# A change to a kernel

A Trainium2 kernel in raw Bass. Each change is traced through the code before it is run; then its result is given, and at the end why.

## The inputs

The reference program's inputs, by name, type and shape:

~~~text
x: float32 [3125, 64]
src: int32 [53125]
dst: int32 [53125]
edge_attr_64: float32 [53125, 64]
L0_gnn_W: float32 [64, 64]
L1_gnn_W_msg: float32 [2, 192, 128]
L1_gnn_b_msg: float32 [2, 128]
L1_gnn_W_ih: float32 [2, 128, 192]
L1_gnn_W_hh: float32 [2, 64, 192]
L1_gnn_b_ih: float32 [2, 192]
L1_gnn_b_hh: float32 [2, 192]
~~~

## The kernel

This version passes the check below. Parts that the changes do not touch are left out, as marked.

~~~python
from contextlib import ExitStack
import concourse.bass as bass
from concourse import mybir
N, H, E = 3125, 64, 53125
P = 125
NB = N // P
EC = E // P
GD, WIN = 5, 128
NG = N // GD
SD, SC = 25, 4
NS = N // SD
SWIN = SC * 128
XMAX2 = float(2 ** 30)
LO = 2048.0
EPS = 1e-5
TILE = 4 * P
NT = 7
UNITS = 3 + (NG + 3) // 4
ITS = 15
KW = 126
def blocks_of(t):
    return range(4 * t, min(4 * t + 4, NB))
class Chain:
    def __init__(self, eng, sem):
        self.eng, self.sem, self.n = eng, sem, 0
    def add(self, ins):
        self.n += 1
        ins.then_inc(self.sem, 1)
    def wait(self):
        self.eng.wait_ge(self.sem, self.n)
    def done(self, ins):
        self.add(ins)
        self.wait()
def build(nc, x, src, dst, e, w0, w_msg, b_msg, w_ih, w_hh, b_ih, b_hh, out):
    f32, f16, bf16, i32 = mybir.dt.float32, mybir.dt.float16, mybir.dt.bfloat16, mybir.dt.int32
    ALU, ACT = mybir.AluOpType, mybir.ActivationFunctionType
    ctx = ExitStack()
    with ctx:
        def sb(name, shape, dt=f32):
            return ctx.enter_context(nc.sbuf_tensor(name, shape, dt))
        def sem(name):
            return ctx.enter_context(nc.semaphore(name))
        big = sb("big", [128, (NB * N + 1) // 2])
        HE = sb("HE", [128, N])
        rdeg = sb("rdeg", [128, N])
        X0 = sb("X0", [128, NB, H])
        work = sb("work", [128, 7400])
        ident = sb("ident", [128, 128])
        onesb = sb("onesb", [128, 128], bf16)
        loscale = sb("loscale", [128, 1])
        eps_col = sb("eps_col", [128, 1])
        w0t = sb("w0t", [128, H])
# ... lines 53 to 57 left out
        def carve(base):
            at = [0]
            def take(n, dt=f32):
                words = n if dt in (f32, i32) else (n + 1) // 2
                piece = base[:, at[0]:at[0] + words]
                at[0] += words
                assert at[0] <= base.shape[1], at[0]
                return piece if dt == f32 else piece.bitcast(dt)[:, 0:n]
            return take
        take = carve(work)
        iota_k = take(128, bf16)
        iota_d = take(SD)
        lo2 = take(2 * NG, bf16).rearrange("p (g t) -> p g t", t=2)
        hi2 = take(2 * NG, bf16).rearrange("p (g t) -> p g t", t=2)
        ecode = take(SC * NS).rearrange("p (s c) -> p s c", c=SC)
        one_lo = [take(10 * 128, bf16).rearrange("p (g k) -> p g k", g=10) for _ in range(2)]
        one_hi = [take(10 * KW, bf16).rearrange("p (g k) -> p g k", g=10) for _ in range(2)]
# ... lines 75 to 77 left out
        take = carve(work)
        parts = [take(NB * 2 * H, f16).rearrange("p (b f) -> p b f", b=NB) for _ in range(2)]
        H1 = take(NB * H).rearrange("p (b f) -> p b f", b=NB)
        agg = [take(TILE) for _ in range(2)]
        rz = take(4 * 2 * H).rearrange("p (b f) -> p b f", b=4)
        cand = take(4 * H).rearrange("p (b f) -> p b f", b=4)
        rest = take(4 * H).rearrange("p (b f) -> p b f", b=4)
        bst = take(6 * 4).rearrange("p (b s) -> p b s", b=4)
        mv = take(2 * NB).rearrange("p (b s) -> p b s", b=NB)
        rstd = take(NB)
        take = carve(big)
        dst_i = take(EC + 1, i32)
        src_i = take(EC, i32)
        dst_f, src_f = take(EC + 1), take(EC)
        q5, hi_f, tmp_f, key = take(EC), take(EC), take(EC), take(EC)
        ones = take(128)
        thr = take(6)
        gbase = take(NG)
        sbase = take(NS)
# ... lines 97 to 132 left out
        PS = ctx.enter_context(nc.psum_tensor("PS", [128, 8, 512], f32))
        def bank(b, cols=512, rows=128, n=1):
            return PS[0:rows, b, 0:cols] if n == 1 else PS[0:rows, b:b + n, 0:cols]
        one_eb = one_e.bitcast(bf16).rearrange("p s c (d t) -> p s c d t", t=2)
        W_LOADS = 16 * (2 + 2 * (4 + 2 * 3))
        key_dram = nc.dram_tensor("key_scratch", [E], f32).ap()
        h_dram = nc.dram_tensor("h_scratch", [N, H], f32).ap()
# ... lines 140 to 142 left out
        consts = sem("consts")
# ... lines 144 to 148 left out
        stats_ready, stats_sum, flag_ready = sem("stats_ready"), sem("stats_sum"), sem("flag_ready")
        wt_ready, wt_copied, wp_ready, w_done = sem("wt_ready"), sem("wt_copied"), sem("wp_ready"), sem("w_done")
        dve_c, act_c, pool_c = sem("dve_c"), sem("act_c"), sem("pool_c")
# ... lines 152 to 154 left out
        esum_ready, esum_free = sem("esum_ready"), sem("esum_free")
        e_in = [sem(f"e_in{i}") for i in range(8)]
        e_used = sem("e_used")
        estart_ready = sem("estart_ready")
        build_c = sem("build_c")
        parts_ready = sem("parts_ready")
        sweep_ready, agg_ready = sem("sweep_ready"), sem("agg_ready")
        gates_ready, gates_free = sem("gates_ready"), sem("gates_free")
        var_ready, std_ready = sem("var_ready"), sem("std_ready")
        rz_ready, cand_ready, tanh_ready = sem("rz_ready"), sem("cand_ready"), sem("tanh_ready")
        h_ready, rest_ready, rest_used = sem("h_ready"), sem("rest_ready"), sem("rest_used")
        ht_ready, he_ready = sem("ht_ready"), sem("he_ready")
        idx_ok, estage_in = sem("idx_ok"), sem("estage_in")
        cand_used, w0t_ready = sem("cand_used"), sem("w0t_ready")
        y_ready, out_done = sem("y_ready"), sem("out_done")
        gen_c, stage_in, gone_ready, gused = sem("gen_c"), sem("stage_in"), sem("gone_ready"), sem("gused")
# ... lines 171 to 174 left out
        def _(sp):
            sp.dma_start(dst_i[0:P, 0:EC], dst.rearrange("(p c) -> p c", c=EC)).then_inc(dst_in, 16)
            sp.wait_ge(consts, 1)
            sp.dma_start(dst_i[0:P - 1, EC:EC + 1], dst[EC:E].rearrange("(p c) -> p c", c=EC)[:, 0:1],
                         allow_slow_non_contiguous=True).then_inc(dst_in, 16)
            sp.dma_start(src_i[0:P, :], src.rearrange("(p c) -> p c", c=EC)).then_inc(src_in, 16)
            sp.dma_start(X0[0:P, :, :], x.rearrange("(b p) f -> p b f", p=P)).then_inc(x_in, 16)
            sp.wait_ge(key_ready, 1)
            sp.dma_start(key_dram.rearrange("(p c) -> p c", c=EC), key[0:P, :]).then_inc(key_out, 16)
            def load_window(s, slot):
                at = sp.value_load(estart_i[0:1, bass.ds(s, 1)], min_val=0, max_val=E - SWIN)
                sp.dma_start(ering[:, slot, :, :],
                             e[bass.ds(at, SWIN), :].rearrange("(p c) f -> p c f", c=SC)).then_inc(e_in[slot], 16)
            def usual():
                sp.wait_ge(estart_ready, 1)
                for s in range(8):
                    load_window(s, s)
                with sp.Fori(1, ITS) as it:
                    for s in range(8):
                        sp.wait_ge(e_used, it * 8 + (s - 7))
                        load_window(it * 8 + s, s)
                for s in range(5):
                    sp.wait_ge(e_used, ITS * 8 + s - 7)
                    load_window(ITS * 8 + s, s)
            def general():
                sp.wait_ge(gz_ready, 2)
                e3 = e.rearrange("(p c) f -> p c f", c=EC)
                with sp.Fori(0, EC) as c:
                    sp.wait_ge(gused, c + (EC + 1))
                    sp.dma_start(stage[0:P, H:2 * H], e3[:, bass.ds(c, 1), :].rearrange("p c f -> p (c f)")
                                 ).then_inc(estage_in, 16)
                for r, hbuf in ((1, X0), (2, H1)):
                    sp.wait_ge(h_ready, NT * r)
                    sp.dma_start(h_dram3, hbuf[0:P, :, :]).then_inc(hstore, 16)
                    sp.wait_ge(hstore, 16 * r)
            sp.wait_ge(flag_ready, 1)
            bad_inputs = sp.value_load(flag[0:1, 0:1], min_val=0, max_val=5)
            with sp.If(bad_inputs == 0):
                usual()
            with sp.Else():
                general()
            sp.wait_ge(y_ready, 1)
            sp.dma_start(out3, H1[0:P, :, :]).then_inc(out_done, 16)
            sp.wait_ge(out_done, 16)
        @block.gpsimd
        def _(pool):
            pool.memset(dst_i[:, EC:EC + 1], N).then_inc(consts, 1)
            pool.memset(ones, 1.0).then_inc(consts, 1)
            pool.memset(onesb[:, :], 1.0).then_inc(consts, 1)
            pool.memset(ident[:, :], 0.0).then_inc(pool_c, 1)
            pool.wait_ge(pool_c, 1)
            pool.affine_select(out=ident[:, :], in_=ident[:, :], compare_op=ALU.not_equal, fill=1.0, base=0,
                               pattern=[[-1, 128]], channel_multiplier=1).then_inc(consts, 1)
            pool.iota(thr[:, 0:5], pattern=[[GD * P, 5]], base=0, channel_multiplier=GD,
                      allow_small_or_imprecise_dtypes=True).then_inc(consts, 1)
            pool.iota(thr[:, 5:6], pattern=[[0, 1]], base=0, channel_multiplier=SD,
                      allow_small_or_imprecise_dtypes=True).then_inc(consts, 1)
            pool.memset(stats, 0.0).then_inc(consts, 1)
            pool.memset(loscale[0:H, :], 1.0).then_inc(consts, 1)
            pool.wait_ge(consts, 8)
            pool.memset(loscale[H:128, :], 1.0 / LO).then_inc(consts, 1)
            pool.wait_ge(consts, 9)
            pool.memset(eps_col[:, :], EPS).then_inc(consts, 1)
            pool.iota(iota_k, pattern=[[1, 128]], base=0, channel_multiplier=0,
                      allow_small_or_imprecise_dtypes=True).then_inc(consts, 1)
            pool.iota(iota_d, pattern=[[1, SD]], base=0, channel_multiplier=0,
                      allow_small_or_imprecise_dtypes=True).then_inc(consts, 1)
            for j, total in enumerate((E, E, N, E - N, N * H)):
                pool.memset(bad[0:1, j:j + 1], float(total)).then_inc(consts, 1)
            pool.wait_ge(rows_ready, 1)
            dst_rows = dst.rearrange("(r c) -> r c", c=EC)
# ... lines 246 to 249 left out
            pool.iota(gbase, pattern=[[P, NG]], base=0, channel_multiplier=0,
                      allow_small_or_imprecise_dtypes=True).then_inc(consts, 1)
            pool.iota(sbase, pattern=[[SD, NS]], base=0, channel_multiplier=0,
                      allow_small_or_imprecise_dtypes=True).then_inc(consts, 1)
# ... lines 254 to 263 left out
            def general():
                pool.iota(iota_n, pattern=[[1, N]], base=0, channel_multiplier=0,
                          allow_small_or_imprecise_dtypes=True).then_inc(gz_ready, 1)
                pool.memset(zero_st, 0.0).then_inc(pass_zeroed, 1)
                pool.memset(stage, 1.0).then_inc(pass_zeroed, 1)
                pool.wait_ge(gused, EC + 1)
                pool.memset(stage[:, 0:H], 0.0).then_inc(gz_ready, 1)
                pool.wait_ge(gused, 2 * EC + 1)
                pool.memset(stage[:, H:2 * H], 0.0).then_inc(gz_ready, 1)
                for r in range(3):
                    if r:
                        pool.wait_ge(hstore, 16 * r)
                    table = x if r == 0 else h_dram
                    with pool.Fori(0, EC) as c:
                        pool.wait_ge(gused, c + ((2 + r) * EC + 1))
                        pool.tensor_copy(idx_now[0:P, :], src_i[0:P, bass.ds(c, 1)]).then_inc(idx_set, 1)
                        pool.wait_ge(idx_set, c + (r * EC + 1))
                        pool.sem_inc(idx_ok, 1)
                        pool.indirect_dma_start(out=stage[0:P, 0:H], out_offset=None, in_=table,
                                                in_offset=bass.IndirectOffsetOnAxis(ap=idx_now[0:P, 0:1], axis=0)
                                                ).then_inc(stage_in, 16)
            pool.wait_ge(flag_ready, 1)
            bad_inputs = pool.value_load(flag[0:1, 0:1], min_val=0, max_val=5)
            with pool.If(bad_inputs == 0):
                pool.wait_ge(flag_ready, 1)
            with pool.Else():
                general()
        @block.vector
        def _(dve):
            ch = Chain(dve, dve_c)
            v = nc.vector
            MAGIC = 12582912.0
            dve.wait_ge(dst_in, 32)
            ch.done(v.tensor_copy(dst_f[0:P, :], dst_i[0:P, :]))
            dve.wait_ge(consts, 17)
            v.tensor_scalar(diag[0:P, 0:P], ident[0:P, 0:P], dst_f[0:P, 0:1], None, ALU.mult).then_inc(first_diag, 1)
            ch.done(v.tensor_scalar(q5[0:P, :], dst_f[0:P, 0:EC], 0.2, -0.4, ALU.mult, ALU.add))
            ch.done(v.tensor_scalar(q5[0:P, :], q5[0:P, :], MAGIC, -MAGIC, ALU.add, ALU.add))
# ... lines 302 to 339 left out
            dve.wait_ge(win_t, 1)
            ch.done(v.tensor_copy(key_i[:, 0:500], bank(0, 500)))
            ch.done(v.tensor_copy(key_i[:, 500:NG], bank(1, NG - 500)))
            dve.wait_ge(consts, 19)
            ch.done(v.tensor_scalar(lo_i, key_i, 127, None, ALU.bitwise_and))
            ch.done(v.tensor_scalar(hi_i, key_i, 7, None, ALU.logical_shift_right))
            v.tensor_copy(lo2, lo_i.unsqueeze(2).to_broadcast([128, NG, 2]))
# ... lines 347 to 385 left out
            def build_step(it, ng, ns):
                dve.wait_ge(esum_ready, it + 1)
                for k in range(0, ns, 4):
                    m = min(4, ns - k)
                    v.tensor_tensor(one_e[:, k:k + m, :, :],
                                    ecode[:, bass.ds(it * 8 + k, m), :].unsqueeze(3).to_broadcast([128, m, SC, SD]),
                                    iota_d.unsqueeze(1).unsqueeze(1).to_broadcast([128, m, SC, SD]),
                                    ALU.is_equal).then_inc(onee_ready, 1)
                for h in range((ng + 9) // 10):
                    m = min(10, ng - 10 * h)
                    dve.wait_ge(unit_ready, it * 10 + (1, 3, 6, 8)[h])
                    for two, codes, w in ((one_lo[h % 2], lo2, 128), (one_hi[h % 2], hi2, KW)):
                        v.tensor_tensor(
                            two[:, 0:m, :].rearrange("p g (k t) -> p g k t", t=2),
                            codes[:, bass.ds(it * 40 + 10 * h, m), :].unsqueeze(2).to_broadcast([128, m, w // 2, 2]),
                            iota_k[:, 0:w].rearrange("p (k t) -> p k t", t=2).unsqueeze(1).to_broadcast([128, m, w // 2, 2]),
                            ALU.is_equal).then_inc(one_ready, 1)
                cols = bass.ds(it * 200, ns * SD)
                dve.wait_ge(esum_ready, it + 2)
                v.reciprocal(rdeg[:, cols], bank(6, ns * SD)).then_inc(build_c, 1)
                dve.wait_ge(build_c, it + 1)
                v.tensor_tensor(HE[H:128, cols], PS[H:128, 5, 0:ns * SD], rdeg[H:128, cols], ALU.mult
                                ).then_inc(esum_free, 1)
            def mean(T, t, gen):
                w = len(blocks_of(t)) * P
                if T >= 2:
                    dve.wait_ge(gates_ready, T - 1)
                if gen:
                    from_ = sums[:, TILE * t:TILE * t + w]
                else:
                    dve.wait_ge(sweep_ready, T + 1)
                    from_ = bank(T % 2, w)
                v.tensor_tensor(agg[T % 2][:, 0:w], from_, rdeg[:, TILE * t:TILE * t + w], ALU.mult
                                ).then_inc(agg_ready, 1)
            def moments(y, t):
                for i, b in enumerate(blocks_of(t)):
                    ch.add(v.bn_stats(bst[0:P, i, :], y[0:P, b, :]))
                ch.wait()
                for i, b in enumerate(blocks_of(t)):
                    ch.add(v.bn_aggr(mv[0:P, b, :], bst[0:P, i, :]))
                ch.wait()
            def normalize(y, blks):
                for b in blks:
                    ch.add(v.tensor_scalar(y[0:P, b, :], y[0:P, b, :], mv[0:P, b, 0:1], rstd[0:P, b:b + 1],
                                           ALU.subtract, ALU.mult))
                ch.wait()
            def hand_over(T, h, t, gen):
                blks = blocks_of(t)
                sl = slice(blks[0], blks[-1] + 1)
                if gen:
                    dve.sem_inc(h_ready, 1)
                    return
                p = parts[(T // NT + 1) % 2]
                v.tensor_copy(p[0:P, sl, 0:H], h[0:P, sl, :]).then_inc(h_ready, 1)
                dve.wait_ge(h_ready, T + 1)
                if T >= 1:
                    dve.wait_ge(rest_used, T)
                v.tensor_tensor(rest[0:P, 0:len(blks), :], h[0:P, sl, :], p[0:P, sl, 0:H], ALU.subtract
                                ).then_inc(rest_ready, 1)
            def gcn(t, gen):
                T, blks = t, blocks_of(t)
                n, sl = len(blks), slice(blks[0], blks[-1] + 1)
                mean(T, t, gen)
                dve.wait_ge(gates_ready, T + 1)
                ins = v.tensor_tensor(X0[0:P, sl, :], X0[0:P, sl, :],
                                      bank(2 + 2 * (T % 2), n * H, P).rearrange("p (b f) -> p b f", f=H), ALU.add)
                ins.then_inc(gates_free, 1)
                dve.wait_ge(gates_free, T + 1)
                moments(X0, t)
                v.tensor_copy(rstd[0:P, sl], mv[0:P, sl, 1]).then_inc(var_ready, 1)
                dve.wait_ge(std_ready, T + 1)
                ch.done(v.reciprocal(rstd[0:P, sl], rstd[0:P, sl]))
                normalize(X0, blks)
                hand_over(T, X0, t, gen)
            def gru(r, t, gen):
                T, blks = NT * (r + 1) + t, blocks_of(t)
                n, sl = len(blks), slice(blks[0], blks[-1] + 1)
                old = X0 if r == 0 else H1
                gates = bank(2 + 2 * (T % 2), 512, P, 2).rearrange("p a (b f) -> p (a b) f", b=2)
                mean(T, t, gen)
                dve.wait_ge(rz_ready, T - NT + 1)
                ch.done(v.tensor_tensor(cand[0:P, 0:n, :], rz[0:P, 0:n, 0:H], gates[:, 0:n, 3 * H:4 * H], ALU.mult))
                v.tensor_tensor(cand[0:P, 0:n, :], cand[0:P, 0:n, :], gates[:, 0:n, 2 * H:3 * H], ALU.add
                                ).then_inc(gates_free, 1)
                dve.wait_ge(tanh_ready, T - NT + 1)
                ch.done(v.tensor_tensor(H1[0:P, sl, :], old[0:P, sl, :], cand[0:P, 0:n, :], ALU.subtract))
                ch.done(v.tensor_tensor(H1[0:P, sl, :], H1[0:P, sl, :], rz[0:P, 0:n, H:2 * H], ALU.mult))
                v.tensor_tensor(H1[0:P, sl, :], H1[0:P, sl, :], cand[0:P, 0:n, :], ALU.add).then_inc(cand_used, 1)
                dve.wait_ge(cand_used, T - NT + 1)
                if r == 0:
                    hand_over(T, H1, t, gen)
                else:
                    ch.done(v.tensor_tensor(H1[0:P, sl, :], H1[0:P, sl, :], X0[0:P, sl, :], ALU.add))
                    moments(H1, t)
            def rounds(gen):
                for t in range(NT):
                    gcn(t, gen)
                for r in range(2):
                    if gen:
                        neg_h(r)
                        general_pass(3 + r)
                    for t in range(NT):
                        gru(r, t, gen)
                v.tensor_copy(rstd[0:P, :], mv[0:P, :, 1]).then_inc(var_ready, 1)
                dve.wait_ge(std_ready, NT + 1)
                ch.done(v.reciprocal(rstd[0:P, :], rstd[0:P, :]))
                normalize(H1, range(NB))
                dve.sem_inc(y_ready, 1)
            def usual():
                dve.sem_inc(esum_free, 1)
                with dve.Fori(0, ITS) as it:
                    build_step(it, 40, 8)
                build_step(ITS, 25, 5)
                dve.wait_ge(unit_ready, UNITS)
                ch.done(v.tensor_copy(parts[0][0:P, :, 0:H], X0[0:P, :, :]))
                ch.done(v.tensor_tensor(H1[0:P, :, :], X0[0:P, :, :], parts[0][0:P, :, 0:H], ALU.subtract))
                v.tensor_scalar(parts[0][0:P, :, H:2 * H], H1[0:P, :, :], LO, None, ALU.mult).then_inc(parts_ready, 1)
                rounds(False)
            def general_pass(q):
                with dve.Fori(0, EC) as c:
                    dve.wait_ge(gused, c + (q * EC + 1))
                    v.tensor_scalar(one_n[0:P, :], iota_n[0:P, :], dst_f[0:P, bass.ds(c, 1)], None, ALU.is_equal
                                    ).then_inc(gone_ready, 1)
                dve.wait_ge(pass_done, q + 1)
                for t in range(NT):
                    w = len(blocks_of(t)) * P
                    ch.add(v.tensor_copy(sums[:, TILE * t:TILE * t + w], bank(t, w)))
                ch.wait()
                dve.sem_inc(sums_ready, 1)
            def neg_h(r):
                dve.wait_ge(he_ready, NT * (r + 1))
                ch.done(v.tensor_tensor(hneg[0:H, :], maskm1[0:H, :], HE[0:H, :], ALU.mult))
                v.tensor_copy(hneg[H:H + 1, :], maskm1[H:H + 1, :]).then_inc(neg_ready, 1)
            def general():
                dve.wait_ge(gz_ready, 1)
                for r in range(2):
                    ch.done(v.tensor_copy(wg_l[r][:, 0:H], wmt[r][:, 0:H]))
                    v.tensor_copy(wg_l[r][:, H:H + 1], bm_in[r]).then_inc(gen_c, 1)
                for r in range(2):
                    dve.wait_ge(gen_c, 3 + r)
                    ch.done(v.tensor_copy(w_gen[r][0:H + 1, 0:3 * H], bank(r, 3 * H, H + 1)))
                    v.memset(w_gen[r][0:H + 1, 3 * H:4 * H], 0.0).then_inc(neg_ready, 1)
                general_pass(0)
                ch.done(v.tensor_scalar(maskm1, sums, 1.0, -1.0, ALU.min, ALU.add))
                ch.done(v.tensor_scalar(sums, sums, 1.0, None, ALU.max))
                ch.done(v.reciprocal(rdeg[:, :], sums))
                general_pass(1)
                ch.done(v.tensor_tensor(HE[H:128, :], sums[H:128, :], rdeg[H:128, :], ALU.mult))
                general_pass(2)
                rounds(True)
# ... lines 536 to 544 left out
        def _(act):
# ... lines 546 to 557 left out
            for r in range(2):
                act.activation(bm3[r], bm_in[r].to_broadcast([128, 3]), ACT.Copy).then_inc(act_c, 1)
                act.wait_ge(wt_ready, r + 1)
                act.activation(wmt[r], bank(6 + r, 4 * H), ACT.Copy).then_inc(wt_copied, 1)
            def unit(it, u, n):
                act.wait_ge(unit_ready, it * 10 + (u + 4))
                act.activation(
                    A3[:, :, bass.ds(it * 200 + 20 * u, n * GD)].rearrange("p s (g d) -> p s g d", g=n),
                    bank(u % 5, n * P).rearrange("p (g s d) -> p s g d", g=n, d=GD), ACT.Copy
                ).then_inc(unit_free, 1)
            def rounds(gen):
                def hand_over(T, t):
                    blks = blocks_of(t)
                    n, w, sl = len(blks), len(blks) * P, slice(blks[0], blks[-1] + 1)
                    if not gen:
                        act.wait_ge(rest_ready, T + 1)
                        a.activation(parts[(T // NT + 1) % 2][0:P, sl, H:2 * H], rest[0:P, 0:n, :], ACT.Copy,
                                     scale=LO).then_inc(rest_used, 1)
                    act.wait_ge(ht_ready, T + 1)
                    a.activation(HE[0:H, TILE * t:TILE * t + w], bank(6, w, H), ACT.Copy).then_inc(he_ready, 1)
                for t in range(NT):
                    blks = blocks_of(t)
                    sl = slice(blks[0], blks[-1] + 1)
                    act.wait_ge(var_ready, t + 1)
                    a.activation(rstd[0:P, sl], rstd[0:P, sl], ACT.Sqrt, bias=eps_col[0:P, 0:1]).then_inc(std_ready, 1)
                    hand_over(t, t)
                for r in range(2):
                    for t in range(NT):
                        T, n = NT * (r + 1) + t, len(blocks_of(t))
                        gates = bank(2 + 2 * (T % 2), 512, P, 2).rearrange("p a (b f) -> p (a b) f", b=2)
                        act.wait_ge(gates_ready, T + 1)
                        if T > NT:
                            act.wait_ge(cand_used, T - NT)
                        a.activation(rz[0:P, 0:n, :], gates[:, 0:n, 0:2 * H], ACT.Sigmoid).then_inc(rz_ready, 1)
                        act.wait_ge(gates_free, T + 1)
                        a.activation(cand[0:P, 0:n, :], cand[0:P, 0:n, :], ACT.Tanh).then_inc(tanh_ready, 1)
                        if r == 0:
                            hand_over(T, t)
                act.wait_ge(var_ready, NT + 1)
                a.activation(rstd[0:P, :], rstd[0:P, :], ACT.Sqrt, bias=eps_col[0:P, 0:1]).then_inc(std_ready, 1)
            def usual():
                act.sem_inc(unit_free, 5)
                with act.Fori(0, ITS) as it:
                    for u in range(10):
                        unit(it, u, 4)
                for u in range(7):
                    unit(ITS, u, 4 if u < 6 else 1)
                rounds(False)
            act.wait_ge(flag_ready, 1)
            bad_inputs = act.value_load(flag[0:1, 0:1], min_val=0, max_val=5)
            with act.If(bad_inputs == 0):
# ... lines 609 to 612 left out
        def _(pe):
# ... lines 614 to 643 left out
            def build_step(it, ng, ns):
                def adjacency(h):
                    m = min(10, ng - 10 * h)
                    pe.wait_ge(one_ready, it * 8 + (2 * h + 2))
                    for i in range(m):
                        g = 10 * h + i
                        u, k = g // 4, g % 4
                        if k == 0:
                            pe.wait_ge(unit_free, it * 10 + (u + 1))
                        ins = mm(bank(u % 5)[:, k * P:k * P + P], one_lo[h % 2][:, i, :], one_hi[h % 2][:, i, 0:P],
                                 start=True, stop=True)
                        if k == 3 or g == ng - 1:
                            ins.then_inc(unit_ready, 1)
                def edge_features(k):
                    m = min(4, ns - k)
                    pe.wait_ge(onee_ready, it * 2 + (k // 4 + 1))
                    for s in range(k, k + m):
                        pe.wait_ge(e_in[s], it * 16 + 16)
                        for c in range(SC):
                            ins = mm(PS[H:128, 5, s * SD:(s + 1) * SD], ering[:, s, c, :], one_e[:, s, c, :],
                                     start=(c == 0), stop=(c == SC - 1))
                        ins.then_inc(e_used, 1)
                halves = (ng + 9) // 10
                pe.wait_ge(esum_free, it + 1)
                adjacency(0)
                edge_features(0)
                adjacency(1)
                edge_features(4)
                for c in range(SC):
                    ins = mm(bank(6, ns * SD).rearrange("p (s d) -> p s d", d=SD), onesb[:, :],
                             one_eb[:, 0:ns, c, :, 1], start=(c == 0), stop=(c == SC - 1))
                ins.then_inc(esum_ready, 1)
                for h in range(2, halves):
                    adjacency(h)
            def sweep(T, t):
                w = len(blocks_of(t)) * P
                if t == 0:
                    if T == 0:
                        pe.wait_ge(parts_ready, 1)
                    else:
                        pe.wait_ge(h_ready, T)
                        pe.wait_ge(rest_used, T)
                if T >= 2:
                    pe.wait_ge(agg_ready, T - 1)
                p = parts[(T // NT) % 2]
                for s in range(NB):
                    ins = mm(bank(T % 2, w), p[0:P, s, :], A3[0:P, s, TILE * t:TILE * t + w],
                             start=(s == 0), stop=(s == NB - 1))
                ins.then_inc(sweep_ready, 1)
            def dense(T, t, gen):
                if T >= 2:
                    pe.wait_ge(gates_free, T - 1)
                pe.wait_ge(agg_ready, T + 1)
                r = T // NT - 1
                for i, b in enumerate(blocks_of(t)):
                    mean = agg[T % 2][:, i * P:(i + 1) * P]
                    own = HE[:, b * P:(b + 1) * P]
                    if r < 0:
                        ins = mm(PS[0:P, 2 + 2 * (T % 2), i * H:(i + 1) * H], mean, w0t[:, :], start=True, stop=True)
                        continue
                    at = 2 + 2 * (T % 2) + i // 2
                    lo = (i % 2) * 4 * H
                    mm(PS[0:P, at, lo:lo + 4 * H], own, w_he[r][:, :], start=True, stop=False)
                    mm(PS[0:P, at, lo:lo + 3 * H], mean, w_ag[r][:, :], start=False, stop=False)
                    if gen:
                        mm(PS[0:P, at, lo:lo + 4 * H], hneg[0:H + 1, b * P:(b + 1) * P], w_gen[r][0:H + 1, :],
                           start=False, stop=False)
                    ins = mm(PS[0:P, at, lo:lo + 4 * H], onesb[0:3, 0:P], bias3[r][0:3, :], start=False, stop=True)
                ins.then_inc(gates_ready, 1)
            def transposed(T, t, h):
                pe.wait_ge(h_ready, T + 1)
                if T >= 1:
                    pe.wait_ge(he_ready, T)
                for i, b in enumerate(blocks_of(t)):
                    ins = nc.tensor.transpose(bank(6, 512, H)[:, i * P:(i + 1) * P], h[0:P, b, :], ident[0:P, 0:P])
                ins.then_inc(ht_ready, 1)
            def rounds(gen):
                for rnd in range(3):
                    if gen:
                        general_pass(2 + rnd)
                    h = (X0, H1, None)[rnd]
                    if rnd:
                        pe.wait_ge(he_ready, NT * rnd)
                    if not gen:
                        sweep(NT * rnd, 0)
                    for t in range(NT):
                        T = NT * rnd + t
                        if not gen and t + 1 < NT:
                            sweep(T + 1, t + 1)
                        dense(T, t, gen)
                        if t and h is not None:
                            transposed(T - 1, t - 1, h)
                    if h is not None:
                        transposed(NT * rnd + NT - 1, NT - 1, h)
            def usual():
                pe.sem_inc(unit_ready, 3)
                pe.sem_inc(esum_ready, 1)
                with pe.Fori(0, ITS) as it:
                    build_step(it, 40, 8)
                build_step(ITS, 25, 5)
                pe.wait_ge(unit_free, 5 + UNITS - 3)
                pe.wait_ge(esum_free, ITS + 2)
                rounds(False)
            def general_pass(q):
                if q:
                    pe.wait_ge(sums_ready, q)
                if q > 2:
                    pe.wait_ge(he_ready, NT * (q - 2))
                    pe.wait_ge(gates_free, NT * (q - 2))
                    pe.wait_ge(neg_ready, 2 + q - 2)
                if q == 0:
                    pe.wait_ge(pass_zeroed, 2)
                tiles = [(t, len(blocks_of(t)) * P) for t in range(NT)]
                for t, w in tiles:
                    mm(bank(t, w), zero_st[0:P, :], iota_n[0:P, TILE * t:TILE * t + w], start=True, stop=False)
                with pe.Fori(0, EC) as c:
                    pe.wait_ge(gone_ready, c + (q * EC + 1))
                    if q == 1:
                        pe.wait_ge(estage_in, c * 16 + 16)
                    if q >= 2:
                        pe.wait_ge(stage_in, c * 16 + ((q - 2) * EC + 1) * 16)
                    for t, w in tiles:
                        ins = mm(bank(t, w), stage[0:P, :], one_n[0:P, TILE * t:TILE * t + w], start=False, stop=False)
                    ins.then_inc(gused, 1)
                for t, w in tiles:
                    ins = mm(bank(t, w), zero_st[0:P, :], iota_n[0:P, TILE * t:TILE * t + w], start=False, stop=True)
                ins.then_inc(pass_done, 1)
            def general():
                pe.wait_ge(gen_c, 2)
                for r in range(2):
                    mm(bank(r, 3 * H, H + 1), wg_l[r], wi_in[r], start=True, stop=True).then_inc(gen_c, 1)
                pe.wait_ge(neg_ready, 2)
                pe.wait_ge(gz_ready, 1)
                pe.sem_inc(gused, 1)
                general_pass(0)
                general_pass(1)
                rounds(True)
# ... lines 781 to 787 left out
_INS = ["x", "src", "dst", "edge_attr_64", "L0_gnn_W", "L1_gnn_W_msg", "L1_gnn_b_msg", "L1_gnn_W_ih", "L1_gnn_W_hh",
        "L1_gnn_b_ih", "L1_gnn_b_hh"]
def kernel(**inputs):
# ... lines 791 to 795 left out
    for name in _INS:
        a = np.ascontiguousarray(inputs[name])
        arrays[f"in_{name}"] = a
        args.append(nc.dram_tensor(f"in_{name}", a.shape, mybir.dt.from_np(a.dtype), kind="ExternalInput").ap())
    out = nc.dram_tensor("out_0", (N, H), mybir.dt.float32, kind="ExternalOutput").ap()
# ... lines 801 to 804 left out
~~~

## The check

Each version is built for the chip and then run in the instruction-level simulator with its race detector on. The run must end, and the outputs must be finite and agree with the reference within bounds. A version can fail by a data race, a semaphore race, a deadlock, NaN or inf, wrong values, a read of memory that it has not written, or a refusal by the build. The simulator fills memory that was never written with NaN and refuses most reads of bytes that still belong to an earlier tile. The race detector takes semaphore waits and drains, with what follows from them, as order. Queue order serves between TensorE's matmuls and transposes, except in the row-tile case below; on another engine it does not order a compute instruction's write after an earlier compute instruction's read, whatever the distance. It also counts as data races, when nothing orders them, two engines on one PSUM bank and 32-partition quadrant, reads included; two matmuls from different row tiles of one tiling mode into one bank and quadrant; and two Pool instructions in which different Q7 cores both read or both write the same 16 partitions, the cores being counted from each operand's start partition. A wait on an engine's compute instruction covers its earlier compute instructions. Most reads of SBUF or PSUM bytes last written under another tensor's name are refused, padding included.

## Change 1, to the kernel above

~~~diff
--- before.py
+++ after.py
@@ -46,6 +46,7 @@
         X0 = sb("X0", [128, NB, H])
         work = sb("work", [128, 7400])
         ident = sb("ident", [128, 128])
+        ones = sb("ones", [128, 128])
         onesb = sb("onesb", [128, 128], bf16)
         loscale = sb("loscale", [128, 1])
         eps_col = sb("eps_col", [128, 1])
@@ -85,12 +86,13 @@
         bst = take(6 * 4).rearrange("p (b s) -> p b s", b=4)
         mv = take(2 * NB).rearrange("p (b s) -> p b s", b=NB)
         rstd = take(NB)
+        rnode = take(NB)
+        rdiag = H1[:, 0:8, :].rearrange("p b f -> p (b f)")[:, 0:TILE].rearrange("p (b c) -> p b c", c=P)
         take = carve(big)
         dst_i = take(EC + 1, i32)
         src_i = take(EC, i32)
         dst_f, src_f = take(EC + 1), take(EC)
         q5, hi_f, tmp_f, key = take(EC), take(EC), take(EC), take(EC)
-        ones = take(128)
         thr = take(6)
         gbase = take(NG)
         sbase = take(NS)
@@ -156,7 +158,6 @@
         e_in = [sem(f"e_in{i}") for i in range(8)]
         e_used = sem("e_used")
         estart_ready = sem("estart_ready")
-        build_c = sem("build_c")
         parts_ready = sem("parts_ready")
         sweep_ready, agg_ready = sem("sweep_ready"), sem("agg_ready")
         gates_ready, gates_free = sem("gates_ready"), sem("gates_free")
@@ -164,6 +165,8 @@
         rz_ready, cand_ready, tanh_ready = sem("rz_ready"), sem("cand_ready"), sem("tanh_ready")
         h_ready, rest_ready, rest_used = sem("h_ready"), sem("rest_ready"), sem("rest_used")
         ht_ready, he_ready = sem("ht_ready"), sem("he_ready")
+        esum_copied, deg_ready, rdiag_ready = sem("esum_copied"), sem("deg_ready"), sem("rdiag_ready")
+        spread_ready, rdeg_ready, emean_ready = sem("spread_ready"), sem("rdeg_ready"), sem("emean_ready")
         idx_ok, estage_in = sem("idx_ok"), sem("estage_in")
         cand_used, w0t_ready = sem("cand_used"), sem("w0t_ready")
         y_ready, out_done = sem("y_ready"), sem("out_done")
@@ -219,7 +222,7 @@
         @block.gpsimd
         def _(pool):
             pool.memset(dst_i[:, EC:EC + 1], N).then_inc(consts, 1)
-            pool.memset(ones, 1.0).then_inc(consts, 1)
+            pool.memset(ones[:, :], 1.0).then_inc(consts, 1)
             pool.memset(onesb[:, :], 1.0).then_inc(consts, 1)
             pool.memset(ident[:, :], 0.0).then_inc(pool_c, 1)
             pool.wait_ge(pool_c, 1)
@@ -239,6 +242,8 @@
                       allow_small_or_imprecise_dtypes=True).then_inc(consts, 1)
             pool.iota(iota_d, pattern=[[1, SD]], base=0, channel_multiplier=0,
                       allow_small_or_imprecise_dtypes=True).then_inc(consts, 1)
+            for two in one_lo:
+                pool.memset(two[:, :, KW:128], 0.0).then_inc(consts, 1)
             for j, total in enumerate((E, E, N, E - N, N * H)):
                 pool.memset(bad[0:1, j:j + 1], float(total)).then_inc(consts, 1)
             pool.wait_ge(rows_ready, 1)
@@ -285,7 +290,11 @@
             pool.wait_ge(flag_ready, 1)
             bad_inputs = pool.value_load(flag[0:1, 0:1], min_val=0, max_val=5)
             with pool.If(bad_inputs == 0):
-                pool.wait_ge(flag_ready, 1)
+                for t in range(NT):
+                    cols = slice(TILE * t, TILE * t + len(blocks_of(t)) * P)
+                    pool.wait_ge(rdeg_ready, t + 1)
+                    nc.gpsimd.tensor_tensor(HE[H:128, cols], HE[H:128, cols], rdeg[H:128, cols], ALU.mult
+                                            ).then_inc(emean_ready, 1)
             with pool.Else():
                 general()
         @block.vector
@@ -295,7 +304,7 @@
             MAGIC = 12582912.0
             dve.wait_ge(dst_in, 32)
             ch.done(v.tensor_copy(dst_f[0:P, :], dst_i[0:P, :]))
-            dve.wait_ge(consts, 17)
+            dve.wait_ge(consts, 19)
             v.tensor_scalar(diag[0:P, 0:P], ident[0:P, 0:P], dst_f[0:P, 0:1], None, ALU.mult).then_inc(first_diag, 1)
             ch.done(v.tensor_scalar(q5[0:P, :], dst_f[0:P, 0:EC], 0.2, -0.4, ALU.mult, ALU.add))
             ch.done(v.tensor_scalar(q5[0:P, :], q5[0:P, :], MAGIC, -MAGIC, ALU.add, ALU.add))
@@ -340,7 +349,7 @@
             dve.wait_ge(win_t, 1)
             ch.done(v.tensor_copy(key_i[:, 0:500], bank(0, 500)))
             ch.done(v.tensor_copy(key_i[:, 500:NG], bank(1, NG - 500)))
-            dve.wait_ge(consts, 19)
+            dve.wait_ge(consts, 21)
             ch.done(v.tensor_scalar(lo_i, key_i, 127, None, ALU.bitwise_and))
             ch.done(v.tensor_scalar(hi_i, key_i, 7, None, ALU.logical_shift_right))
             v.tensor_copy(lo2, lo_i.unsqueeze(2).to_broadcast([128, NG, 2]))
@@ -394,19 +403,22 @@
                 for h in range((ng + 9) // 10):
                     m = min(10, ng - 10 * h)
                     dve.wait_ge(unit_ready, it * 10 + (1, 3, 6, 8)[h])
-                    for two, codes, w in ((one_lo[h % 2], lo2, 128), (one_hi[h % 2], hi2, KW)):
+                    for two, codes in ((one_lo[h % 2], lo2), (one_hi[h % 2], hi2)):
                         v.tensor_tensor(
-                            two[:, 0:m, :].rearrange("p g (k t) -> p g k t", t=2),
-                            codes[:, bass.ds(it * 40 + 10 * h, m), :].unsqueeze(2).to_broadcast([128, m, w // 2, 2]),
-                            iota_k[:, 0:w].rearrange("p (k t) -> p k t", t=2).unsqueeze(1).to_broadcast([128, m, w // 2, 2]),
+                            two[:, 0:m, 0:KW].rearrange("p g (k t) -> p g k t", t=2),
+                            codes[:, bass.ds(it * 40 + 10 * h, m), :].unsqueeze(2).to_broadcast([128, m, KW // 2, 2]),
+                            iota_k[:, 0:KW].rearrange("p (k t) -> p k t", t=2).unsqueeze(1).to_broadcast([128, m, KW // 2, 2]),
                             ALU.is_equal).then_inc(one_ready, 1)
-                cols = bass.ds(it * 200, ns * SD)
-                dve.wait_ge(esum_ready, it + 2)
-                v.reciprocal(rdeg[:, cols], bank(6, ns * SD)).then_inc(build_c, 1)
-                dve.wait_ge(build_c, it + 1)
-                v.tensor_tensor(HE[H:128, cols], PS[H:128, 5, 0:ns * SD], rdeg[H:128, cols], ALU.mult
-                                ).then_inc(esum_free, 1)
+            def spread(t):
+                blks = blocks_of(t)
+                if t:
+                    dve.wait_ge(spread_ready, t)
+                v.tensor_tensor(rdiag[0:P, 0:len(blks), :], ident[0:P, 0:P].unsqueeze(1).to_broadcast([P, len(blks), P]),
+                                rnode[0:P, blks[0]:blks[-1] + 1].unsqueeze(2).to_broadcast([P, len(blks), P]),
+                                ALU.mult).then_inc(rdiag_ready, 1)
             def mean(T, t, gen):
+                if T < NT and not gen:
+                    dve.wait_ge(rdeg_ready, t + 1)
                 w = len(blocks_of(t)) * P
                 if T >= 2:
                     dve.wait_ge(gates_ready, T - 1)
@@ -445,11 +457,10 @@
             def gcn(t, gen):
                 T, blks = t, blocks_of(t)
                 n, sl = len(blks), slice(blks[0], blks[-1] + 1)
-                mean(T, t, gen)
                 dve.wait_ge(gates_ready, T + 1)
-                ins = v.tensor_tensor(X0[0:P, sl, :], X0[0:P, sl, :],
-                                      bank(2 + 2 * (T % 2), n * H, P).rearrange("p (b f) -> p b f", f=H), ALU.add)
-                ins.then_inc(gates_free, 1)
+                v.tensor_tensor(X0[0:P, sl, :], X0[0:P, sl, :],
+                                bank(2 + 2 * (T % 2), n * H, P).rearrange("p (b f) -> p b f", f=H), ALU.add
+                                ).then_inc(gates_free, 1)
                 dve.wait_ge(gates_free, T + 1)
                 moments(X0, t)
                 v.tensor_copy(rstd[0:P, sl], mv[0:P, sl, 1]).then_inc(var_ready, 1)
@@ -462,7 +473,6 @@
                 n, sl = len(blks), slice(blks[0], blks[-1] + 1)
                 old = X0 if r == 0 else H1
                 gates = bank(2 + 2 * (T % 2), 512, P, 2).rearrange("p a (b f) -> p (a b) f", b=2)
-                mean(T, t, gen)
                 dve.wait_ge(rz_ready, T - NT + 1)
                 ch.done(v.tensor_tensor(cand[0:P, 0:n, :], rz[0:P, 0:n, 0:H], gates[:, 0:n, 3 * H:4 * H], ALU.mult))
                 v.tensor_tensor(cand[0:P, 0:n, :], cand[0:P, 0:n, :], gates[:, 0:n, 2 * H:3 * H], ALU.add
@@ -478,25 +488,30 @@
                     ch.done(v.tensor_tensor(H1[0:P, sl, :], H1[0:P, sl, :], X0[0:P, sl, :], ALU.add))
                     moments(H1, t)
             def rounds(gen):
-                for t in range(NT):
-                    gcn(t, gen)
-                for r in range(2):
-                    if gen:
-                        neg_h(r)
-                        general_pass(3 + r)
+                for rnd in range(3):
+                    if gen and rnd:
+                        neg_h(rnd - 1)
+                        general_pass(2 + rnd)
                     for t in range(NT):
-                        gru(r, t, gen)
+                        if rnd == 0 and not gen:
+                            spread(t)
+                        mean(NT * rnd + t, t, gen)
+                        if rnd == 0:
+                            gcn(t, gen)
+                        else:
+                            gru(rnd - 1, t, gen)
                 v.tensor_copy(rstd[0:P, :], mv[0:P, :, 1]).then_inc(var_ready, 1)
                 dve.wait_ge(std_ready, NT + 1)
                 ch.done(v.reciprocal(rstd[0:P, :], rstd[0:P, :]))
                 normalize(H1, range(NB))
                 dve.sem_inc(y_ready, 1)
             def usual():
-                dve.sem_inc(esum_free, 1)
                 with dve.Fori(0, ITS) as it:
                     build_step(it, 40, 8)
                 build_step(ITS, 25, 5)
                 dve.wait_ge(unit_ready, UNITS)
+                dve.wait_ge(deg_ready, 1)
+                ch.done(v.reciprocal(rnode[0:P, :], bank(7, NB, P)))
                 ch.done(v.tensor_copy(parts[0][0:P, :, 0:H], X0[0:P, :, :]))
                 ch.done(v.tensor_tensor(H1[0:P, :, :], X0[0:P, :, :], parts[0][0:P, :, 0:H], ALU.subtract))
                 v.tensor_scalar(parts[0][0:P, :, H:2 * H], H1[0:P, :, :], LO, None, ALU.mult).then_inc(parts_ready, 1)
@@ -565,7 +580,16 @@
                     A3[:, :, bass.ds(it * 200 + 20 * u, n * GD)].rearrange("p s (g d) -> p s g d", g=n),
                     bank(u % 5, n * P).rearrange("p (g s d) -> p s g d", g=n, d=GD), ACT.Copy
                 ).then_inc(unit_free, 1)
+            def edge_sums(it, ns):
+                cols = bass.ds(it * 200, ns * SD)
+                act.wait_ge(esum_ready, it + 2)
+                act.activation(HE[H:128, cols], PS[H:128, 5, 0:ns * SD], ACT.Copy).then_inc(esum_copied, 1)
+                act.activation(rdeg[0:1, cols], PS[0:1, 6, 0:ns * SD], ACT.Copy).then_inc(esum_free, 1)
             def rounds(gen):
+                def spread(t):
+                    w = len(blocks_of(t)) * P
+                    act.wait_ge(spread_ready, t + 1)
+                    a.activation(rdeg[:, TILE * t:TILE * t + w], bank(7, w), ACT.Copy).then_inc(rdeg_ready, 1)
                 def hand_over(T, t):
                     blks = blocks_of(t)
                     n, w, sl = len(blks), len(blks) * P, slice(blks[0], blks[-1] + 1)
@@ -575,9 +599,13 @@
                                      scale=LO).then_inc(rest_used, 1)
                     act.wait_ge(ht_ready, T + 1)
                     a.activation(HE[0:H, TILE * t:TILE * t + w], bank(6, w, H), ACT.Copy).then_inc(he_ready, 1)
+                if not gen:
+                    spread(0)
                 for t in range(NT):
                     blks = blocks_of(t)
                     sl = slice(blks[0], blks[-1] + 1)
+                    if not gen and t + 1 < NT:
+                        spread(t + 1)
                     act.wait_ge(var_ready, t + 1)
                     a.activation(rstd[0:P, sl], rstd[0:P, sl], ACT.Sqrt, bias=eps_col[0:P, 0:1]).then_inc(std_ready, 1)
                     hand_over(t, t)
@@ -597,10 +625,17 @@
                 a.activation(rstd[0:P, :], rstd[0:P, :], ACT.Sqrt, bias=eps_col[0:P, 0:1]).then_inc(std_ready, 1)
             def usual():
                 act.sem_inc(unit_free, 5)
+                act.sem_inc(esum_free, 1)
                 with act.Fori(0, ITS) as it:
-                    for u in range(10):
+                    for u in range(5):
                         unit(it, u, 4)
-                for u in range(7):
+                    edge_sums(it, 8)
+                    for u in range(5, 10):
+                        unit(it, u, 4)
+                for u in range(5):
+                    unit(ITS, u, 4)
+                edge_sums(ITS, 5)
+                for u in range(5, 7):
                     unit(ITS, u, 4 if u < 6 else 1)
                 rounds(False)
             act.wait_ge(flag_ready, 1)
@@ -675,26 +710,35 @@
                 ins.then_inc(esum_ready, 1)
                 for h in range(2, halves):
                     adjacency(h)
-            def sweep(T, t):
+            def sweep(T, t, first, last):
                 w = len(blocks_of(t)) * P
-                if t == 0:
-                    if T == 0:
-                        pe.wait_ge(parts_ready, 1)
-                    else:
-                        pe.wait_ge(h_ready, T)
-                        pe.wait_ge(rest_used, T)
-                if T >= 2:
+                if first == 0 and T >= 2:
                     pe.wait_ge(agg_ready, T - 1)
                 p = parts[(T // NT) % 2]
-                for s in range(NB):
+                for s in range(first, last):
+                    if t == 0 and T and s % 4 == 0:
+                        pe.wait_ge(h_ready, T - NT + s // 4 + 1)
+                        pe.wait_ge(rest_used, T - NT + s // 4 + 1)
                     ins = mm(bank(T % 2, w), p[0:P, s, :], A3[0:P, s, TILE * t:TILE * t + w],
                              start=(s == 0), stop=(s == NB - 1))
-                ins.then_inc(sweep_ready, 1)
+                if last == NB:
+                    ins.then_inc(sweep_ready, 1)
+            def spread(t):
+                w = len(blocks_of(t)) * P
+                pe.wait_ge(rdiag_ready, t + 1)
+                if t:
+                    pe.wait_ge(rdeg_ready, t)
+                mm(bank(7, w), ones[0:P, :], rdiag[0:P, 0:w // P, :].rearrange("p b c -> p (b c)"),
+                   start=True, stop=True).then_inc(spread_ready, 1)
             def dense(T, t, gen):
                 if T >= 2:
                     pe.wait_ge(gates_free, T - 1)
                 pe.wait_ge(agg_ready, T + 1)
                 r = T // NT - 1
+                if r >= 0:
+                    pe.wait_ge(he_ready, NT * r + t + 1)
+                if r == 0 and not gen:
+                    pe.wait_ge(emean_ready, t + 1)
                 for i, b in enumerate(blocks_of(t)):
                     mean = agg[T % 2][:, i * P:(i + 1) * P]
                     own = HE[:, b * P:(b + 1) * P]
@@ -718,31 +762,40 @@
                     ins = nc.tensor.transpose(bank(6, 512, H)[:, i * P:(i + 1) * P], h[0:P, b, :], ident[0:P, 0:P])
                 ins.then_inc(ht_ready, 1)
             def rounds(gen):
+                hs = (X0, H1)
+                if gen:
+                    for rnd in range(3):
+                        general_pass(2 + rnd)
+                        for t in range(NT):
+                            dense(NT * rnd + t, t, gen)
+                            if rnd < 2:
+                                transposed(NT * rnd + t, t, hs[rnd])
+                    return
+                pe.wait_ge(parts_ready, 1)
                 for rnd in range(3):
-                    if gen:
-                        general_pass(2 + rnd)
-                    h = (X0, H1, None)[rnd]
-                    if rnd:
-                        pe.wait_ge(he_ready, NT * rnd)
-                    if not gen:
-                        sweep(NT * rnd, 0)
                     for t in range(NT):
                         T = NT * rnd + t
-                        if not gen and t + 1 < NT:
-                            sweep(T + 1, t + 1)
-                        dense(T, t, gen)
-                        if t and h is not None:
-                            transposed(T - 1, t - 1, h)
-                    if h is not None:
-                        transposed(NT * rnd + NT - 1, NT - 1, h)
+                        sweep(T, t, 0, 10)
+                        if T > 1 and T - 2 < 2 * NT:
+                            transposed(T - 2, (T - 2) % NT, hs[(T - 2) // NT])
+                        if rnd == 0:
+                            spread(t)
+                        if T:
+                            dense(T - 1, (T - 1) % NT, gen)
+                        sweep(T, t, 10, NB)
+                dense(3 * NT - 1, NT - 1, gen)
             def usual():
                 pe.sem_inc(unit_ready, 3)
                 pe.sem_inc(esum_ready, 1)
                 with pe.Fori(0, ITS) as it:
                     build_step(it, 40, 8)
                 build_step(ITS, 25, 5)
+                pe.wait_ge(esum_free, ITS + 2)
+                for b in range(NB):
+                    ins = mm(bank(7)[0:P, b:b + 1], rdeg[0:1, b * P:(b + 1) * P], ones[0:1, 0:1], start=True, stop=True)
+                ins.then_inc(deg_ready, 1)
                 pe.wait_ge(unit_free, 5 + UNITS - 3)
-                pe.wait_ge(esum_free, ITS + 2)
+                pe.wait_ge(esum_copied, ITS + 1)
                 rounds(False)
             def general_pass(q):
                 if q:
~~~

### Trace

1. Hunks in order.
 - `ones` leaves the carve of `big` and becomes its own [128,128] f32 tensor.
 - `rnode` (25 words) is added in `work`; `rdiag` is a view of `H1` words 0..499 shaped [128,4,125].
 - `build_c` goes. `esum_copied`, `deg_ready`, `rdiag_ready`, `spread_ready`, `rdeg_ready` and `emean_ready` come.
 - Pool: the memset of `ones` is respelled, two memsets of `one_lo[...][:, :, KW:128]` increment `consts`, and seven `tensor_tensor` scale `HE[H:128]` by `rdeg`.
 - DVE: the `consts` waits become 19 and 21; `one_lo` is compared over 126 columns; the reciprocal and edge mean leave `build_step`; `spread(t)` is new; `mean` moves into `rounds`; `usual` gains a reciprocal from bank 7.
 - ACT: `edge_sums` evacuates banks 5 and 6, `spread` evacuates bank 7, and the units split 5 + 5.
 - PE: `sweep` is split at 10, `spread` writes bank 7, `dense` gains waits, `rounds` is re-pipelined, and 25 one-column matmuls go into bank 7.

2. `consts`. By hand: dst_i 1, ones 2, onesb 3, ident 4, `thr` 5 and 6, stats 7, `loscale[0:H]` 8, upper `loscale` 9, eps 10, iota_k 11, iota_d 12, the two new memsets 14, five `bad` 19, gbase 20, sbase 21. The DVE waits of 19 and 21 match the former 17 and 19. Waits by other engines on `consts` may sit in left-out lines and are not judged.

3. Space in `work`. parts 3200, H1 1600, agg 1000, rz 512, cand 256, rest 256, bst 24, mv 50, rstd 25, rnode 25 make 6948 of 7400 words. `rdiag` needs 500 of the 512 words of `H1[:, 0:8, :]`. The SBUF total cannot be formed because lines 53 to 57 are left out; the growth is 512 bytes.

4. One-hot columns. Can columns 126 and 127 of `one_lo` be unwritten when PE reads all 128? Pool zeroes them, DVE waits `consts` 21 before the build, and PE waits `one_ready`. They feed output rows 126 and 127, while `sweep` reads `A3[0:P, ...]`. No harm follows.

5. `esum_free`. ACT starts it at 1 by `act.sem_inc(esum_free, 1)` and adds one per `edge_sums`, 16 in all, reaching 17 = ITS + 2. PE waits `it + 1` per step. The first activation waits `esum_ready` 2, which PE reaches only after `esum_free` 1, so the two increments cannot be mixed up. `esum_copied` ends at 16 = ITS + 1. Columns: 15 × 200 + 125 = 3125, so row 0 of `rdeg` is complete before `rdeg[0:1, b * P:(b + 1) * P]` is read.

6. Does DVE lose an order by dropping the `esum_ready` wait of `it + 2`? The next step begins with `dve.wait_ge(esum_ready, it + 1)` in its own numbering, which is the same event, before `one_e` is rewritten. For `one_lo[0]`, h = 0 of a step waits `unit_ready` 10·it + 1. With the initial 3, that means 8 units of the previous step are done, groups 0..31, so h = 2 (groups 20..29) has been consumed. The buffers stay protected.

7. Degree transpose. K = 1, M = 125, N = 1 into column b of bank 7; each is a single group with start. A later start clears bits and not data, as the Trainium skill's PSUM page states, so the earlier columns survive. `ins.then_inc(deg_ready, 1)` on the last serves, because matmuls complete in program order. DVE then waits `deg_ready` 1 and writes `rnode` with `ch.done`.

8. Pool multiply. `HE[H:128, cols]` was written by `edge_sums` on ACT, before ACT's `spread` on the same queue, so `rdeg_ready` t + 1 covers both operands. Both are SBUF, legal for Pool. Its start partition is 64, but the earlier printed Pool work up to `consts` 21 is behind DVE's wait, which precedes `rdeg_ready` through `rdiag_ready` and `spread_ready`.

9. DVE at the end of `usual`, where the alias of `H1` matters:
 `ch.done(v.tensor_tensor(H1[0:P, :, :], X0[0:P, :, :], parts[0][0:P, :, 0:H], ALU.subtract))`
 `v.tensor_scalar(parts[0][0:P, :, H:2 * H], H1[0:P, :, :], LO, None, ALU.mult).then_inc(parts_ready, 1)`
 `rounds(False)`
 The second reads all 1600 words of `H1` on partitions 0..124 and is not in the chain. The next DVE instruction is `spread(0)`: `if t:` skips its wait for t = 0, and `v.tensor_tensor(rdiag[0:P, 0:len(blks), :], ...)` writes `H1` words 0..499 on the same partitions.

10. Is anything between them an order? `rounds` reaches `spread(0)` with no wait, since rnd is 0 and gen is False. `parts_ready` is waited on only by PE. Formerly the first DVE instruction after it was `mean(0)`, behind `sweep_ready` 1, which PE reaches after `parts_ready`. The check states that queue order on an engine other than TensorE does not order a compute instruction's write after an earlier compute instruction's read. The write of `rdiag` for t = 0 is therefore unordered with the read of `H1`: a data race on every schedule.

11. The remaining places: the first trips of the rounds. DVE at t = 0 runs `spread(0)` (`rdiag_ready` 1), `mean(0)`, then `gcn(0)`, which starts with `dve.wait_ge(gates_ready, T + 1)` = 1. `gates_ready` 1 comes from `dense(0)`.

12. PE at T = 0 runs `sweep(0, 0, 0, 10)`, `spread(0)`, and the second half of the sweep. At T = 1 it runs `sweep(1, 1, 0, 10)`, then `spread(1)`, which does `pe.wait_ge(rdiag_ready, 2)`, and only then `dense(0)`. `rdiag_ready` 2 comes from DVE's `spread(1)`, which stands after `gcn(0)`. PE waits for DVE and DVE waits for PE. ACT adds nothing that frees either: its `spread(1)` waits `spread_ready` 2. This is a certain deadlock, later than step 10.

13. Later in the rounds, `sweep` at t = 0 waits `h_ready` and `rest_ready`'s consumer per four blocks: T = 7, s = 0 needs `h_ready` 1, s = 24 needs 7. `transposed(5)` is issued at T = 7 after the first ten blocks, which need only tiles 0..2. No further cycle is seen there, and the run does not reach it.

14. Weighing. Two faults hold on every schedule. The unordered rewrite of `H1` through `rdiag` happens at the first `spread`, with both instructions issued before any engine is stuck. The cycle between `rdiag_ready` 2 and `gates_ready` 1 is met after that, during `gcn(0)`. The forecast is a data race on the `H1`/`rdiag` bytes, with the deadlock behind it should the race not be reported until the run stops.

Verdict before the run: it fails with a data race (chance of passing: 2 in 100).

### Result

The version failed with a data race.

~~~text
RaceCondition: Single-core race (core 0)
WRITE(work) without proper synchronization with prior op READ(work) which is DVE instruction #251, but this WRITE is only synchronized with DVE instructions through #250.
Prior Instruction I-976 : DVE TensorScalarPtr wait:S[dve_c]>=80 out=[dt.float16@work_set+64:[[14800, 125], [128, 25], [1, 64]]] in=[dt.float32@work_set+3200:[[7400, 125], [1, 1600]], 2048] op0=AluOpType.mult reverse0=False op1=AluOpType.bypass reverse1=False apply_transpose=False is_tensor_scalar_addr=False is_scalar_tensor_tensor=False is_tensor_tensor_scan=False negate_second_output=False  update:S[parts_ready]++1
Current Instruction I-977 : DVE TensorTensor out=[dt.float32@work_set+3200:[[7400, 125], [1, 500]]] in=[dt.float32@ident_set:[[128, 125], [0, 4], [1, 125]], dt.float32@work_set+6923:[[7400, 125], [1, 4], [0, 125]]] op=AluOpType.mult  update:S[rdiag_ready]++1
~~~

## Trying a fix

Steps 9 and 10 found it: I-976 is the `parts_ready` multiply reading `H1` at `work` word 3200, and I-977 is `spread(0)` writing 500 words there, synchronized only through DVE #250. Wait for `parts_ready` 1. Step 12's `rdiag_ready`/`gates_ready` cycle also needs `spread(t + 1)` before `gcn(t)`.

~~~diff
--- before.py
+++ after.py
@@ -414,4 +414,6 @@
                 if t:
                     dve.wait_ge(spread_ready, t)
+                else:
+                    dve.wait_ge(parts_ready, 1)
                 v.tensor_tensor(rdiag[0:P, 0:len(blks), :], ident[0:P, 0:P].unsqueeze(1).to_broadcast([P, len(blks), P]),
                                 rnode[0:P, blks[0]:blks[-1] + 1].unsqueeze(2).to_broadcast([P, len(blks), P]),
@@ -494,7 +496,9 @@
                         general_pass(2 + rnd)
                     for t in range(NT):
-                        if rnd == 0 and not gen:
-                            spread(t)
+                        if rnd == 0 and t == 0 and not gen:
+                            spread(0)
                         mean(NT * rnd + t, t, gen)
+                        if rnd == 0 and t + 1 < NT and not gen:
+                            spread(t + 1)
                         if rnd == 0:
                             gcn(t, gen)
~~~

The wait on `parts_ready` covers the read before `rdiag` is written. After `mean(t)`, DVE needs only `spread_ready` t + 1 for the next diagonal, so PE gets `rdiag_ready` t + 2 and goes on to `dense(t)`. `mean(6)` still waits for `rdeg_ready` 7, which protects `rdiag` before the first GRU writes `H1`. Each count stays at seven. The main risk is an unreached access in the new rounds or the Pool multiply; no printed cycle remains. Chance of passing: 84 in 100.

The patched version passed the check.

The run confirms that both edits together let the check pass; neither was tested alone, and the patched version was not run on a chip. The wait on `parts_ready` 1 orders the existing read before the write of `rdiag`, and moving `spread(t + 1)` ahead of `gcn(t)` opens the cycle. The patch gives up the freedom to start `spread(0)` before that multiply ends, and it puts `gcn(t)` behind `spread(t + 1)` in DVE's queue; the wait of that `spread` on `spread_ready` t + 1 is already met, since `mean(t)` has waited for `rdeg_ready` t + 1. The printed code shows no other place to mend.

## Why change 1 failed

The deciding rule comes from the check's text: on DVE, queue order does not order a compute instruction's write after an earlier compute instruction's read. Before the change, the same read was followed by `mean(0)`, behind `sweep_ready` 1, which PE reaches after `parts_ready`.

The second fault has its own rule: PE and DVE each take their instructions in order, so two waits never end when the increment that each needs stands, on the other engine, behind the other wait. Here `dense(0)`, which raises `gates_ready`, stands behind PE's wait for `rdiag_ready` 2, and `spread(1)`, which raises `rdiag_ready`, stands behind DVE's wait for `gates_ready` 1.

Whether a chip would return wrong values from the race is open. The Trainium skill's VectorE page has the next op wait until the pipe empties, yet says that one that is not held starts earlier; the stale values that it reports between two DVE instructions are of a read after a write, while the pair here is a write after a read.

The trace in hindsight. Steps 9 and 10 decided it; they name the very pair of the message.

The deadlock of step 12 stands in the code of the failing version, but the run stopped at the race, so it was not met there; by the code it would hang a chip.

The result confirms `H1` at word 3200 and `rnode` at 6923, as step 3's sizes give. Step 3 left the SBUF total open over left-out lines; the build reached simulation.

To carry over. When a new scratch tile is laid over an existing buffer, list the last reads and writes of that buffer on every engine, the writing engine included, and check that each is ordered before the first write of the new tile. Under this check queue order on an engine other than TensorE does not order a compute instruction's write after an earlier compute instruction's read.
